# Graph layer: batch norm, 17-tap convolution, message passing and GRU gates

A Trainium2 kernel in Tile, and a series of changes to it. Each change is traced through the code, then its result is given.

The kernel processes 32 batches of 512 nodes with 256 features. It applies batch norm and a first projection, a 17-tap convolution done as 25 transformed products in each of seven groups, message passing over masked adjacency tiles, and GRU gates. Python generators in `streams` are advanced under a host-side time model (`now`, `dve.free`, `act.free`, `LAG`), which chooses the order in which instructions are traced and, in places such as `spread` after change 4, which of two forms is traced. Constants live in `const`, opened through `pool_of` with one slot for each tag, the tap transforms in `prep`, convolution operands and weights in `cv`, gate data in `late`, and the PSUM tiles are `ps_g`, `ps_c` (later `ps_c0` and `ps_c1`) and `ps_acc`. What orders the engines on the chip is the tracked dependencies between tile accesses and the release of slots, with DRAM tensors such as `HD`, `CD`, `ND_` and `WD` passing data between the stages.

## The inputs

The reference program's inputs, by name, type and shape:

~~~text
x: float32 [32, 512, 256]
adj: float32 [32, 512, 512]
L0_gnn_w_se: float32 [3, 256]
L0_gnn_b_se: float32 [3]
L0_gnn_conv1_w: float32 [256, 256, 1]
L0_gnn_bn1_g: float32 [256]
L0_gnn_bn1_b: float32 [256]
L0_gnn_bn1_m: float32 [256]
L0_gnn_bn1_v: float32 [256]
L0_gnn_conv2_w: float32 [256, 256, 17]
L0_gnn_bn2_g: float32 [256]
L0_gnn_bn2_b: float32 [256]
L0_gnn_bn2_m: float32 [256]
L0_gnn_bn2_v: float32 [256]
L0_gnn_w_msg: float32 [256, 256]
L0_gnn_b_msg: float32 [256]
L0_gnn_w_ih: float32 [768, 512]
L0_gnn_b_ih: float32 [768]
L0_gnn_w_hh: float32 [768, 256]
L0_gnn_b_hh: float32 [768]
~~~

## The kernel

This version passes the check below. Parts that the changes do not touch are left out, as marked.

~~~python
from contextlib import ExitStack
import concourse.bass as bass
import concourse.tile as tile
from concourse import mybir
from concourse.masks import make_identity
from concourse._compat import with_exitstack
F32 = mybir.dt.float32
AF = mybir.ActivationFunctionType
ALU = mybir.AluOpType
PSUM = bass.MemoryType.PSUM
P = 128
EPS = 1e-5
TAPS = 17
PAD = 8
_VECS = [
    ("bn1_g", 2), ("bn1_b", 2), ("bn1_m", 2), ("bn1_v", 2),
    ("bn2_g", 2), ("bn2_b", 2), ("bn2_m", 2), ("bn2_v", 2),
    ("b_ih", 6), ("b_hh", 6),
]
_COL = {}
_NCOL = 0
for _n, _w in _VECS:
# ... lines 23 to 25 left out
G = 4
U = 29
Q = 18
STARTS = (0, 116, 252, 388, 523, 658, 793, 928)
NG = len(STARTS) - 1
UG = max(j - i for i, j in zip(STARTS, STARTS[1:]))
PER = (STARTS[-1] - STARTS[1]) / (NG - 1) / U
TURNED = 8
LEAD = 9
LONE = 6
HALF = 256
ORDER = (3, 0, 4, 2, 1)
GSCALE = (0.5, -0.5, -1.0 / 6.0, 1.0 / 6.0, 1.0)
# ... lines 39 to 54 left out
):
    nc = tc.nc
    B, N, D = x.shape
    NT = N // P
    ND = D // P
    NH, NZ, RV = ND * UG, 2 * ND * UG, ND * (UG + 1)
    def sizes(g):
        nu = STARTS[g + 1] - STARTS[g]
        return nu, ND * nu, 2 * ND * nu, ND * (nu + 1)
    now = 0.0
    LAG = 0.17
    BUSY = 0.5
    HAND = 0.04
    MADE, BORN = {}, {}
    def region(a):
        step = a.ap[0][0]
        size = 1 + sum((c - 1) * s for s, c in a.ap[1:])
        if a.tensor.name in ON_DRAM or step == 0:
            return 0, 1, a.offset, a.offset + size + step * (a.ap[0][1] - 1)
        p, f = divmod(a.offset, step)
        return p, p + a.ap[0][1], f, f + size
    def met(name, r):
        for k, end in MADE.get(name, {}).items():
            if k[0] < r[1] and r[0] < k[1] and k[2] < r[3] and r[2] < k[3]:
                yield k, end
    def released(name):
        return max([BORN.get(name, 0.0), *MADE.get(name, {}).values()])
    def done(*tiles):
        at = 0.0
        for a in tiles:
            for k, end in met(a.tensor.name, region(a)):
                if k[4]:
                    at = max(at, end + HAND)
        return at
# ... lines 89 to 109 left out
    class Pool:
        def __init__(self, pool, bufs, on_dram=False):
            self.pool, self.bufs, self.on_dram, self.rings = pool, bufs, on_dram, {}
            self.made, self.born = [], 0.0
        def tile(self, shape, dtype, **more):
            t = self.pool.tile(shape, dtype, **more)
            self.made.append(t.tensor.name)
            BORN[t.tensor.name] = self.born
            if self.on_dram:
                ON_DRAM.add(t.tensor.name)
            elif "name" in more:
                ring = self.rings.setdefault(more["name"], [])
                n = more.get("bufs", self.bufs)
                if len(ring) >= n:
                    BORN[t.tensor.name] = released(ring[-n]) + HAND
                ring.append(t.tensor.name)
            return t
        def over(self):
            return max(map(released, self.made)) + HAND
        def free(self, name, bufs=None):
            ring, n = self.rings.get(name, []), bufs or self.bufs
            return released(ring[-n]) + HAND if len(ring) >= n else 0.0
    ON_DRAM = set()
    def pool_of(where, name, bufs, **more):
        pool = where.enter_context(tc.tile_pool(name=name, bufs=bufs, **more))
        return Pool(pool, bufs, more.get("space") == bass.MemoryType.DRAM)
# ... lines 136 to 145 left out
    def elements(t):
        n = 1
        for k in t.shape[1:]:
            n *= k
        return n
    FLOW, LANES = [], {}
    class Engine:
        def __init__(self, name, engine, fixed, each, tail):
            self.name, self.engine, self.free = name, engine, 0.9
            self.fixed, self.each, self.tail = fixed, each, tail
        def dma_start(self, dst, src, **more):
            run = 4 * min(dst.ap[-1][1], src.ap[-1][1])
            name = "P" if self.name == "POOL" else "H"
            lanes = LANES.setdefault(name, [0.0] * 8)
            at = max(self.free, after("DMA", [dst], [src]), lanes[0])
            if name == "P":
                issue = 1.1 if run < 512 else 0.78 if run == 1024 else 0.55
            else:
                issue = 0.53 if run < 512 else 0.43 if run == 1024 else 0.37
            self.free = at + issue
            rate = 150e3 if run < 512 else 330e3
            flow = (self.free + 1.85, 4 * elements(dst) * dst.shape[0] / rate)
            FLOW.append(flow)
            FLOW.sort()
            del FLOW[:-96]
            end = 0.0
            for arrives, cost in FLOW:
                end = max(end, arrives) + cost
                if (arrives, cost) == flow:
                    break
            lanes.pop(0)
            lanes.append(end)
            note("DMA", [dst], [src], end)
            self.engine.dma_start(dst, src, **more)
            return end
# ... lines 181 to 195 left out
    def on_pe(out, ins, took):
        nonlocal now
        now = max(now, after("PE", [out], ins)) + took
        note("PE", [out], ins, now + 0.163)
    def matmul(ps, lhsT, rhs, **more):
        nonlocal narrow
        few = lhsT.shape[0] < 32
        on_pe(ps, [lhsT, rhs], (0.2675 if few else max(0.2145, 0.005 + elements(ps) / 600.0)) + 0.1 * (few != narrow))
        narrow = few
        nc.tensor.matmul(ps, lhsT, rhs, **more)
    def turn(ps, a):
        nonlocal narrow
        on_pe(ps, [a], 0.11 + 0.1 * narrow)
        narrow = False
        nc.tensor.transpose(ps, a, ident)
    def keep_warm(n):
        nonlocal now
        for _ in range(n):
            now += 0.11
            nc.tensor.transpose(unused[:, :P], ident, ident)
    def matmul_sum(ps, pairs):
        for i, (lhsT, rhs) in enumerate(pairs):
            matmul(ps, lhsT, rhs, start=(i == 0), stop=(i == len(pairs) - 1))
    def bank():
        return gps.tile([P, N], F32, name="ps_g")
    LATER = []
    def later(t, f):
        LATER.append((t, f))
        LATER.sort(key=lambda e: e[0])
    def settle():
        while LATER:
            LATER.pop(0)[1]()
    STORES = []
    def store_at(t, dst, src):
        todo = [lambda: pool.dma_start(dst, src)]
        def run():
            if todo:
                todo.pop()()
        STORES.append(run)
        later(t, run)
    def settle_stores():
        while STORES:
            STORES.pop(0)()
    XS, HT, HB, HR, HR_AT, HG, XN, XR = {}, {}, {}, {}, {}, {}, {}, {}
    NORMS, NORM_AT = {}, {}
    HD = {b: dram.tile([P, ND, N], F32, name=f"hd{b}") for b in range(B)}
    XD_ = {b: dram.tile([N, D], F32, name=f"xd{b}") for b in range(TURNED, B)}
    CD = {b: dram.tile([P, ND, N], F32, name=f"cd{b}") for b in range(B)}
    ND_ = {(b, d): dram.tile([P, N], F32, name=f"nd{b}_{d}") for b in range(B) for d in range(ND)}
    begun = told = 0
    def fetch(b, xs=None):
        XS[b] = front.tile([P, NT, D], F32, name="x_sb", bufs=2) if xs is None else xs
        step = NT // 2 if b == 0 else NT
        for c in range(0, NT, step):
            sp.dma_start(
                XS[b][:, c : c + step], x[b].rearrange("(c p) d -> p c d", p=P)[:, c : c + step]
            )
    def load(b, xs=None):
        if b not in XS:
            fetch(b, xs)
        NORMS[b] = norm(b)
        NORM_AT[b] = done(XS[b])
    def load_row(b):
        if b not in HR:
            settle_stores()
            HR[b] = front.tile([P, ND, N], F32, name="hT", bufs=2)
            sp.dma_start(HR[b], HD[b])
            HR_AT[b] = done(HR[b])
    def load_graph(b):
        if b < B and b not in HG and begun > b:
            settle_stores()
            HG[b] = front.tile([P, ND, N], F32, name="hTg", bufs=1)
            sp.dma_start(HG[b], HD[b])
    def load_gates(b):
        if b >= B or b in HB:
            return
        settle_stores()
        HB[b] = late.tile([P, ND, N], F32, name="hTb", bufs=2)
        sp.dma_start(HB[b], HD[b])
        HB_AT[b] = done(HB[b])
    def load_conv(b):
        if b < B and b not in XC and evacuated.get(b, 1e9) <= now:
            XC[b] = late.tile([P, ND, N], F32, name="xconv", bufs=2)
            sp.dma_start(XC[b], CD[b])
            XC_AT[b] = done(XC[b])
    def residual(b):
        if b not in XC or b in RES or now < max(XC_AT.get(b, 1e9), HB_AT.get(b, 1e9)):
            return
        dve.tensor_tensor(XC[b], XC[b], HB[b], op=ALU.add)
        RES[b] = 1e9
        def relu():
            act.activation(XC[b], XC[b], AF.Relu)
            RES[b] = act.free + LAG
        later(dve.free + 0.3, relu)
    def load_sums(b, d):
        if b < B and (b, d) not in XN:
            settle_stores()
            XN[b, d] = late.tile([P, N], F32, name="xnb", bufs=2)
            sp.dma_start(XN[b, d], ND_[b, d])
            XN_AT[b] = max(XN_AT.get(b, 0.0), done(XN[b, d]))
    fetch(0)
    fetch(1)
    vec = const.tile([P, _NCOL], F32, name="vec")
    sp.dma_start(vec, vecs)
    w1 = const.tile([P, ND, D], F32, name="w1")
    sp.dma_start(w1, conv1_w)
    prep_ctx = ExitStack()
    prep = pool_of(prep_ctx, "prep", 1)
    wraw = prep.tile([P, ND, 2, 3, 3, D], F32, name="wraw")
    pool.memset(wraw[:, :, 0, 0, 0, :], 0.0)
    wflat = wraw.rearrange("p i a b c o -> p i (a b c) o")
    wmsg = const.tile([P, ND, D + 3], F32, name="wmsg")
    bmsg = const.tile([P, D + 3], F32, name="bmsg")
    ident = const.tile([P, P], F32, name="ident")
    make_identity(nc, ident)
    mhalf = const.tile([P, 4], F32, name="mhalf")
    pool.memset(mhalf, -0.5)
    def rsqrt(dst, var):
        n = dst.shape[-1]
        t = front.tile([P, 4], F32, name="veps")
        dve.tensor_scalar(t[:, :n], var, EPS, None, op0=ALU.add)
        pool.tensor_tensor(dst, t[:, :n], mhalf[:, :n], op=ALU.pow)
    def bn_affine(name):
        g, bb, m, v = (vec[:, _COL[f"{name}_{k}"] : _COL[f"{name}_{k}"] + ND] for k in "gbmv")
        sc = const.tile([P, ND], F32, name=f"{name}_scale")
        sh = const.tile([P, ND], F32, name=f"{name}_shift")
        rs = front.tile([P, ND], F32, name="bn_rs", bufs=1)
        rsqrt(rs, v)
        dve.tensor_tensor(sc, g, rs, op=ALU.mult)
        t = front.tile([P, ND], F32, name="bn_t", bufs=1)
        dve.tensor_tensor(t, m, sc, op=ALU.mult)
        dve.tensor_tensor(sh, bb, t, op=ALU.subtract)
        return sc, sh
    h1 = const.tile([P, Q * RV], F32, name="h1")
    def input_of(g):
        return h1[:, : Q * sizes(g)[3]].rearrange("p (q i v) -> p q i v", q=Q, i=ND)
    def zeros(g):
        at = input_of(g)
        for b in range(B + 1):
            v = U * b - STARTS[g]
            if 0 <= v <= sizes(g)[0]:
                pool.memset(at[:, : Q if v == sizes(g)[0] else LEAD, :, v : v + 1], 0.0)
                if v > 0:
                    pool.memset(at[:, Q - 1 : Q, :, v - 1 : v], 0.0)
    zeros(0)
    class Graphs:
        def __init__(self):
            self.masks, self.asked = {}, 0
            self.aug = front.tile([P, NT, 5], F32, name="aug", bufs=1)
            self.augr = front.tile([P, NT, 4, 32], F32, name="augr", bufs=1)
            self.augl = front.tile([P, NT, 32], F32, name="augl", bufs=1)
# ... lines 347 to 349 left out
            self.left = front.tile([P, P], F32, name="left", bufs=1)
            self.right = front.tile([P, N], F32, name="right", bufs=1)
        def ask(self, more):
            for k in range(self.asked, min(self.asked + more, NT * B)):
                b, c = k // NT, k % NT
                m = self.masks[b, c] = front.tile([P, N], F32, name="m_sb", bufs=4)
                rows = adj[b].rearrange("(k i) m -> i k m", i=32)
                if b < TURNED:
                    sp.dma_start(m, adj[b, c * P : (c + 1) * P, :])
                for g in range(P // 32 if b >= TURNED else 0):
                    at = c * P + 32 * g
                    sp.dma_start(
# ... lines 362 to 364 left out
                self.asked = k + 1
    gr = Graphs()
    def norm(b):
        xs = XS[b]
        st = front.tile([P, NT, 6], F32, name="st")
        mv = front.tile([P, NT, 2], F32, name="mv")
        rstd = front.tile([P, NT], F32, name="rstd")
        shift = front.tile([P, NT], F32, name="shift")
# ... lines 373 to 400 left out
    def norm_t(b, d):
        xn = XS[b]
        if d == 0:
            settle_stores()
            HT[b] = front.tile([P, ND, N], F32, name="hT", bufs=2)
# ... lines 406 to 441 left out
        def get(k, some=n):
            return src[:, k : k + 3 * some - 2 : 3, :]
# ... lines 444 to 452 left out
        def less2(dst, a, b):
            dve.scalar_tensor_tensor(dst, a, -2.0, b, op0=ALU.mult, op1=ALU.add)
# ... lines 455 to 478 left out
    def phases(name, n, rv, bufs):
        t = cv.tile([P, n * RV], F32, name=name, bufs=bufs)
        return t[:, : n * rv].rearrange("p (q e) -> p q e", e=rv)
    def operands(g):
        rv = sizes(g)[3]
        h = h1[:, : Q * rv].rearrange("p (q e) -> p q e", q=Q)
        for x1 in fives(h, 6, rv, lambda: phases("x1", 6, rv, 2), again=True):
            yield None
            if x1 is not None:
                yield from fives(x1, 2, rv, lambda: phases("x2", 2, rv, 6))
    def ends(x2, rv):
# ... lines 490 to 496 left out
    WD = [dram.tile([P, 3, ND, D], F32, name=f"wd{n}") for n in range(25)]
# ... lines 498 to 507 left out
        yield t
        s = t if inplace else new()
        dve.scalar_tensor_tensor(s, get(1), 2.0, t, op0=ALU.mult, op1=ALU.add)
        yield s
    WS, W_AT = [], []
    RING = 6
    PLAIN = 1
    FIRST_FAST = 1
    W_BASE, taken = [], 0
    def new_w():
        nonlocal taken
        taken += 1
        return cv.tile([P, ND, D], F32, name="w", bufs=RING)
    def weights_first():
        outer = [
            taps_of(
                lambda k, i=i: wraw[:, i, :, :, k, :],
                lambda i=i: prep.tile([P, 2, 3, D], F32, name=f"g{i}", bufs=1),
                True,
# ... lines 527 to 529 left out
        for j1 in ORDER:
# ... lines 531 to 534 left out
            inner = [
                taps_of(
                    lambda k, i=i: g[i][:, :, k, :],
                    lambda i=i: prep.tile([P, 2, D], F32, name=f"gg{i}", bufs=2),
                    False,
                )
                for i in range(ND)
            ]
            for j2 in ORDER:
# ... lines 544 to 550 left out
                for k in range(2):
                    for i in range(ND):
                        act.activation(
                            w[k][:, i, :], gg[i][:, k, :], AF.Copy, scale=GSCALE[j1] * GSCALE[j2]
                        )
                    act.dma_start(WD[len(WS)][:, k], w[k])
                WS.append(w)
                W_AT.append(act.free + LAG)
                yield 0.0
    def weights_again():
# ... lines 561 to 570 left out
    again = weights_again()
    def load_weights(done):
        while len(WS) >= 25 and taken < done + RING and next(again, 0) is None:
            pass
# ... lines 575 to 583 left out
    SUMS = []
# ... lines 585 to 587 left out
    def sum_all(to=1e9):
        nonlocal summed_to
        while SUMS and summed_to < to:
            summed_to += 1
            SUMS.pop(0)[1]()
    def summed(g):
# ... lines 594 to 596 left out
        def columns(name, **more):
            return cv.tile([P, NZ], F32, name=name, **more)[:, :nz]
        def add(dst, a, b, op=ALU.add):
            SUMS.append((sums_at, lambda: dve.tensor_tensor(dst, a, b, op=op)))
        def onto(f, z, op=ALU.add):
            SUMS.append((
                sums_at, lambda: dve.tensor_tensor(y[:, :, f], y[:, :, f], z, op=op)
            ))
        def more(dst, a, k, b, op=ALU.add):
            SUMS.append((
                sums_at, lambda: dve.scalar_tensor_tensor(dst, a, k, b, op0=ALU.mult, op1=op)
            ))
# ... lines 609 to 619 left out
        for j1 in ORDER:
# ... lines 621 to 627 left out
            z = cv.tile([P, 3 * NZ], F32, name="z")[:, : 3 * nz].rearrange("p (e n) -> p e n", e=3)
# ... lines 629 to 645 left out
            if j1 == 3:
                def first(z=z):
                    nonlocal y
                    y = cv.tile([P, 9 * NZ], F32, name="y")[:, : 9 * nz].rearrange("p (e f n) -> p e f n", e=3, f=3)
# ... lines 650 to 663 left out
    EVAC, PARTS = [], []
    def batches(g):
        return range(STARTS[g] // U, (STARTS[g + 1] - 1) // U + 1)
    def evacuate():
        t, y, g, b, o = EVAC[0]
        if now < t or act.free > now + 0.9 or len(PARTS) > 1 and now < PARTS[-2]:
            return False
        EVAC.pop(0)
        nu, nh, _, _ = sizes(g)
        v0 = U * b - STARTS[g]
        first, last = max(0, -v0), min(U, nu - v0)
        c = o * nu + v0 + first
        ys = y.rearrange("p e f (h n) -> p (e f) h n", h=2)
        if g == 0 and b < 2:
            if o == 0:
                XC[b] = late.tile([P, ND, N], F32, name="xconv", bufs=2)
# ... lines 680 to 687 left out
            if o == ND - 1:
                evacuated[b] = XC_AT[b] = act.free + LAG
            return True
        part = late.tile([P, Q * U], F32, name="part", bufs=2)[:, : Q * (last - first)]
# ... lines 692 to 696 left out
        PARTS.append(1e9)
        mine = len(PARTS) - 1
        n0, n1 = Q * first, min(Q * last, N)
        def leaves():
            PARTS[mine] = pool.dma_start(CD[b][:, o, n0:n1], part[:, : n1 - n0])
            if o == ND - 1 and last == U:
                evacuated[b] = PARTS[mine]
        later(act.free + 0.2, leaves)
        return True
    AHEAD = 3
    HB_AT, XN_AT, gating = {}, {}, 0
    XC, XC_AT, RES, evacuated = {}, {}, {}, {}
    X2, X_AT, XD = [], [], {}
    at_product = 0
    wide = in_product = exp_waits = False
    pair = None
    freed, made, made_at, bank_at = -1, 0, 0.0, 0.0
    def all_operands():
        for g in range(NG):
            yield from operands(g)
    xs = all_operands()
    def operand_some():
        nonlocal freed
        if len(X2) >= min(at_product + 1 + AHEAD, 25 * NG) or len(X2) >= 25 * made:
            return False
        if len(X2) == 25 * (made - 1) and now < made_at:
            return False
        got = next(xs)
        if got is not None:
            X2.append(got)
            X_AT.append(dve.free + LAG)
            if len(X2) % 25 == 21:
                freed = len(X2) // 25
        return True
    prepare, prepare_at = weights_first(), 26.0
    def prepare_some():
        nonlocal prepare_at
        if len(WS) >= 25 or len(WS) >= at_product + 3 or now < prepare_at or act.free > now + BUSY:
            return False
        prepare_at = next(prepare)
        return True
    def convolution():
        nonlocal at_product, cps, wide, in_product, pair
        def product(ps, *terms, clear=(True, True)):
            for o in range(ND):
                pairs = [
# ... lines 743 to 746 left out
                for n, (lhsT, rhs) in enumerate(pairs):
                    matmul(
                        ps[:, o * nu : (o + 1) * nu], lhsT, rhs,
                        start=(n == 0 and clear[o]), stop=(n == len(pairs) - 1),
                        skip_group_check=True,
                    )
        done = None
        def hand():
            nonlocal done, in_product
            in_product = False
            if done is not None:
                got, done = done, None
                sums.send(got)
        for g in range(NG):
# ... lines 761 to 763 left out
            if g == 1:
                first_ctx.close()
                cps = pool_of(ctx, "cps2", 1, space=PSUM)
                pair = [cps.tile([P, N], F32, name=f"ps_c{k}") for k in range(2)]
                matmul(pair[1][:, :NH], ident, h1[:, :NH], start=True, stop=True)
                wide = True
            for n in range(25):
                at_product = m = 25 * g + n
                if n == 6:
                    yield lambda: not EVAC
                load_weights(W_BASE[m] if m < len(W_BASE) else taken)
                if m == 24:
                    yield lambda: len(WS) >= 25
                if late is None and len(WS) >= 25 and prep.over() <= now + 1.0:
                    late_pools()
                yield lambda: len(X2) > m and len(WS) > m
                if 25 <= m + 1 < 50 and W_AT[m + 1] <= now:
                    third_weight(m + 1)
                for k in (m, m + 1):
                    if 25 <= k < len(X2) and k not in XD and k % 25 != LONE:
                        XD[k] = ends(X2[k], sizes(k // 25)[3])
                        X_AT[k] = dve.free + LAG
                yield max(X_AT[m], W_AT[m], bank_at if g > 0 else 0.0)
                if exp_waits:
                    yield lambda: not exp_waits
                    yield bank_at
                if 25 <= m < 50:
                    third_weight(m)
                    yield W_AT[m]
                w, x2 = WS[m], X2[m]
                if g == 0:
                    ps = cps.tile([P, N], F32, name="ps_c")[:, :nz]
# ... lines 796 to 800 left out
                else:
                    in_product = True
                    ps = [bank_[:, :nh] for bank_ in pair]
                    if n == LONE:
                        for k in range(2):
                            product(ps[k], (1, x2[:, 1 - k, :], k), clear=(True, False))
                    else:
                        product(ps[0], (2, x2[:, 1, :], 0), clear=(True, False))
                        act.activation(ps[1], ps[0], AF.Copy)
                        yield act.free + LAG
                        load_weights(W_BASE[m] + 1)
                        for k in range(2):
                            product(ps[k], (k, XD[m][:, k, :], 0), clear=(False, False))
                        del XD[m]
                WS[m] = X2[m] = None
                done = ps if g > 0 else [ps]
                if g > 0:
                    later(now + 0.3, hand)
                at_product = m + 1
                yield now
                if g > 0:
                    yield lambda: done is None
            hand()
    def late_pools():
        nonlocal late, wih, whh, wsum, tsum
        prep_ctx.close()
        late = pool_of(ctx, "late", 1)
        late.born = prep.over()
        whh = late.tile([P, ND, 3 * D], F32, name="whh")
        wih = late.tile([P, 2 * ND, 3 * D], F32, name="wih")
        sp.dma_start(whh, w_hh)
        sp.dma_start(wih, w_ih)
        wsum = late.tile([P, 2, 3, D], F32, name="wsum")
        tsum = [
            [late.tile([P, n, HALF], F32, name=f"t{k}_{j}") for j, n in enumerate((2, 1, 1))]
            for k in range(2)
        ]
# ... lines 838 to 847 left out
    OPEN, NEW, NEW_DONE, NEW_B, MIXED = 0, [], [], [FIRST_FAST], [0, 0]
    UPDATED, LEFT = [0, 0], [0]
    T_AT, T_STEP = {}, {}
    sums_free = [FIRST_FAST, FIRST_FAST]
    def data_sums(b):
        step = T_STEP.get(b, 0)
        if step == 6 or b >= B - PLAIN or sums_free[step > 3] != b:
            return
        n, k = divmod(step, 2)
# ... lines 857 to 872 left out
    def messages(b, msg, c):
        ps = bank()[:, : D + 3]
        matmul_sum(ps, [(HG[b][:, i, c * P : (c + 1) * P], wmsg[:, i, :]) for i in range(ND)])
        dve.tensor_tensor(msg[:, c, :], ps[:, :D], bmsg[:, :D], op=ALU.add)
        dve.tensor_tensor(gr.aug[:, c, :3], ps[:, D:], bmsg[:, D:], op=ALU.add)
        if c % 2:
            m = msg[:, c - 1 : c + 1, :]
            later(dve.free + 0.3, lambda: act.activation(m, m, AF.Relu))
    def factors():
        aug, augl = gr.aug, gr.augl
        sq = front.tile([P, NT, 3], F32, name="sq", bufs=1)
# ... lines 884 to 899 left out
    def kernel_exp(at):
        nonlocal exp_waits
        exp_waits = False
        if not wide:
            extra = acc.tile([P, N], F32, name="ps_acc")
# ... lines 905 to 915 left out
    def masked(b, at, c):
        if (b, c) not in gr.masks:
            gr.ask(NT * b + c + 1 - gr.asked)
        if b < TURNED:
            m, ps = gr.masks.pop((b, c)), bank()
            for k in range(NT):
                turn(ps[:, k * P : (k + 1) * P], m[:, k * P : (k + 1) * P])
            part = at[:, :, c * P : (c + 1) * P]
            dve.tensor_tensor(part, ps.rearrange("p (k n) -> p k n", k=NT), part, op=ALU.mult)
            later(now + 1.0, lambda: gr.ask(1))
            return
        dve.transpose(gr.right, gr.masks.pop((b, c)))
        if c > 0:
            gr.ask(1)
        dve.tensor_tensor(at[:, c, :], gr.right, at[:, c, :], op=ALU.mult)
    def gather(b, msg, at, d):
        ps = bank()
        matmul_sum(ps, [(msg[:, c, d * P : (d + 1) * P], at[:, c, :]) for c in range(NT)])
        sums = gr.right if d == 0 else at[:, 0, :]
        act.activation(sums, ps, AF.Copy)
        store_at(act.free + 0.4, ND_[b, d], sums)
    XB = x.rearrange("b (k i) d -> b i k d", i=32)
    OB = out.rearrange("b (k i) d -> b i k d", i=32)
# ... lines 939 to 945 left out
    def load_res(b, o):
        if (b, o) not in XR:
            XR[b, o] = late.tile([P, Q * U], F32, name="part", bufs=2)[:, :N]
            blocks(XR[b, o], XB[b], o)
    def begin(b):
        nonlocal begun, turning
        if b >= TURNED:
# ... lines 953 to 962 left out
            HT[b] = front.tile([P, ND, N], F32, name="hT", bufs=2)
# ... lines 964 to 979 left out
        for d in range(ND):
            yield gps.free("ps_g")
            norm_t(b, d)
            if d == ND - 1:
                begun, turning = b + 1, False
                if b < 2 or b >= G:
                    load(b + (G if b < 2 else 2))
            yield now
    def rows(g, b):
        nonlocal made, made_at
        for o in range(ND):
            yield gps.free("ps_g")
            conv1(g, b, o)
            if o == ND - 1 and b == batches(g)[-1]:
                made, made_at = g + 1, act.free + LAG
            yield now
        HT.pop(b, None)
    def graph(b):
# ... lines 998 to 1001 left out
        elif b not in HG:
            load_graph(b)
        yield done(HG[b])
        msg = front.tile([P, NT, D], F32, name="msg", bufs=1)
        for c in range(NT):
            yield gps.free("ps_g")
            messages(b, msg, c)
        told = b + 1
        factors()
        yield max(dve.free + LAG, gps.free("ps_g"))
        load_graph(b + 1)
        factors_t()
        yield act.free + LAG
        settle_stores()
        at = front.tile([P, NT, N], F32, name="at", bufs=1)
        if in_product:
            exp_waits = True
            yield lambda: not in_product
            yield bank_at
        kernel_exp(at)
        yield act.free + 0.3
        for n in range(NT):
            if (b, n) in gr.masks:
                yield max(done(gr.masks[b, n]), gps.free("ps_g") if b < TURNED else 0.0)
            masked(b, at, n)
            if n < NT - 1:
                yield dve.free - 0.2
        settle()
        yield dve.free + LAG
        for d in range(ND):
            yield gps.free("ps_g")
            gather(b, msg, at, d)
            if d == 0 and b >= TURNED:
                gr.ask(1)
            yield now
    def gates(b):
# ... lines 1038 to 1050 left out
        def cols(o, g):
            return slice(g * D + o * P, g * D + (o + 1) * P)
        def products(ps, o, g, ks, then=None, of=None, clear=True):
            sources = ((whh, 0), (wih, 0), (wih, ND))
            of = of or ks
            for k in ks:
                w, at = sources[k]
                for i in range(ND):
                    matmul(
                        ps, w[:, at + i, cols(o, g)], hT[:, i, :] if k == 0 else x_in[2 * k - 2 + i],
                        start=(clear and k == of[0] and i == 0), stop=(k == of[-1] and i == ND - 1),
                        skip_group_check=True,
                    )
                if k == ks[-1] and then is not None:
                    then()
                if k == 2 and o == ND - 1 and g == 2:
                    for d in range(ND):
                        later(now + 2.0, lambda d=d: load_sums(b + 1, d))
                yield now
        def mix_next(r, ps_n, z, o, s):
# ... lines 1071 to 1076 left out
        def mix_last(r, z, o, s):
# ... lines 1078 to 1085 left out
            t = late.tile([P, N], F32, name="o_sb", bufs=1)
# ... lines 1087 to 1090 left out
        def leave(r, t, o):
            nonlocal OPEN
            OPEN -= 1
            dve.transpose(t, r)
            later(dve.free + 0.4, lambda: store(t, o, slice(0, N)))
        def is_last(o):
            return b == B - 1 and o == ND - 1
        def mix_ahead(z, o):
            load_res(b, o)
            y = XR[b, o]
            zh = late.tile([P, Q * U], F32, name="part", bufs=2)[:, :N]
            turned = late.tile([P, N], F32, name="o_sb", bufs=1)
# ... lines 1103 to 1141 left out
        def unit(o):
            r = z = None
            def reset():
# ... lines 1145 to 1149 left out
                r = late.tile([P, N], F32, name="r", bufs=2)
# ... lines 1151 to 1153 left out
            def hidden_half(ps_h, s=slice(0, N)):
                act.activation(
                    ps_h[:, s], ps_h[:, s], AF.Identity, bias=bn[:, o : o + 1], scale=0.5
                )
# ... lines 1158 to 1167 left out
            def reset_later(ps_h, s=slice(0, N)):
                halves.append((ps_h, s))
                later(act.free + 0.3, reset_hidden)
            def update():
# ... lines 1172 to 1175 left out
                z = late.tile([P, N], F32, name="z")
                act.activation(
                    z, ps_z, AF.Tanh, bias=brz[:, ND + o : ND + o + 1], scale=0.5
                )
            def mix(ps_n, s=slice(0, N)):
                nonlocal OPEN
                OPEN += 1
                MIXED[1] += not fast
                later(now + 0.3, lambda r=r, z=z, o=o: mix_next(r, ps_n, z, o, s))
            if fast:
                if o == 0:
                    if b == FIRST_FAST:
                        weight_sums()
                    if RES.get(b, 1e9) > now:
                        yield from some_new(4)
                        yield lambda: RES.get(b, 1e9) < 1e9
                        yield RES[b]
                lo, hi = slice(0, HALF), slice(HALF, N)
                sources = ((whh, hT), (wih, XC[b]))
                def term(ps, weight, data, begin=False, end=False):
                    for k, (w, t) in enumerate(sources):
                        matmul(
                            ps, weight(k, w), data(k, t),
                            start=(begin and k == 0), stop=(end and k == 1), skip_group_check=True,
                        )
                def given(i, g):
                    return lambda k, w: w[:, i, cols(o, g)]
                def summed_w(j):
                    return lambda k, w: wsum[:, k, j, o * P : (o + 1) * P]
                def part_of(i, s):
                    return lambda k, t: t[:, i, s]
                def summed_t(j):
                    at, n = ((0, 0), (0, 1), (1, 0), (2, 0))[j]
                    return lambda k, t: tsum[k][at][:, n]
                def hidden(ps, i):
                    matmul(
                        ps, whh[:, i, cols(o, 2)], hT[:, i, :],
                        start=(i == 0), stop=(i == ND - 1), skip_group_check=True,
                    )
                    if i == ND - 1:
                        hidden_half(ps)
                    yield now
                def spread(ps):
                    dve.tensor_tensor(ps[:, hi], ps_z[:, lo], fifth, op=ALU.add)
                    return dve.free + LAG
                ps_r = acc.tile([P, N], F32, name="ps_acc")
                term(ps_r[:, lo], given(0, 0), part_of(0, lo), begin=True)
                if UPDATED[0] < UPDATED[1]:
                    yield now + 0.5
                    if UPDATED[0] < UPDATED[1]:
                        settle()
                ps_z = acc.tile([P, N], F32, name="ps_acc")
                act.activation(ps_z[:, lo], ps_r[:, lo], AF.Copy)
                copy_at = act.free + LAG
                yield now
                yield from some_new(4 if o == 0 else 2)
# ... lines 1232 to 1237 left out
                yield copy_at
                term(ps_r[:, hi], summed_w(0), summed_t(0))
                term(ps_r[:, lo], given(1, 0), part_of(1, lo))
                term(ps_z[:, lo], summed_w(1), summed_t(2))
                fifth = late.tile([P, HALF], F32, name="fifth")
                act.activation(fifth, ps_r[:, hi], AF.Copy)
                r_at = spread(ps_r)
                yield now
                ps_h = None
                if o == 0 and MIXED[0] == MIXED[1]:
                    ps_h = acc.tile([P, N], F32, name="ps_acc")
                    yield from hidden(ps_h, 0)
                    yield from hidden(ps_h, 1)
                yield from some_new(4)
                yield r_at
                term(ps_z[:, lo], given(0, 1), summed_t(1))
                if o == ND - 1:
                    sums_free[0] = b + 1
                z_at = spread(ps_z)
                yield now
                term(ps_r[:, hi], summed_w(2), part_of(1, hi))
                yield XN_AT[b]
                yield from products(ps_r, o, 0, (2,), reset, clear=False)
                if ps_h is None:
                    if MIXED[0] < MIXED[1]:
                        yield now + 0.5
                        if MIXED[0] < MIXED[1]:
                            settle()
                    ps_h = acc.tile([P, N], F32, name="ps_acc")
# ... lines 1267 to 1269 left out
                if o == 0:
                    yield lambda: (b, 2) in T_AT
                    yield T_AT[b, 2]
                yield z_at
                term(ps_z[:, lo], given(1, 1), summed_t(3))
                if o == ND - 1:
                    sums_free[1] = b + 1
                yield now
                UPDATED[1] += 1
                yield from products(ps_z, o, 1, (2,), update, clear=False)
                if o == 0:
                    load_gates(b + 1)
                def new(k, i, end, ps_h=ps_h, o=o):
                    matmul(
                        ps_h, wih[:, k * ND + i, cols(o, 2)], x_in[2 * k + i],
                        start=False, stop=end, skip_group_check=True,
                    )
                order = (0, 1) if o == 0 else (1, 0)
# ... lines 1288 to 1296 left out
            if not fast:
                ps_r = acc.tile([P, N], F32, name="ps_acc")
                ps_h = None
                yield from products(ps_r, o, 0, (0,), of=(0, 2))
                if o == 0:
                    ps_h = acc.tile([P, N], F32, name="ps_acc")
                    yield from products(ps_h, o, 2, (0,), lambda: hidden_half(ps_h))
                    yield lambda: RES.get(b, 1e9) < 1e9
                    yield RES[b]
                    x_in.extend([XC[b][:, i, :] for i in range(ND)] + [XN[b, d] for d in range(ND)])
                yield from products(ps_r, o, 0, (1, 2), reset, (0, 2))
                if ps_h is None and not is_last(o):
                    ps_h = acc.tile([P, N], F32, name="ps_acc")
                    yield from products(ps_h, o, 2, (0,), lambda: hidden_half(ps_h))
                if ps_h is not None:
                    reset_later(ps_h)
                else:
                    parts = []
                    for s in (slice(0, N - P), slice(N - P, N)):
                        ps = acc.tile([P, N], F32, name="ps_acc")
# ... lines 1317 to 1325 left out
                ps_z = acc.tile([P, N], F32, name="ps_acc")
# ... lines 1327 to 1357 left out
    def norm_ahead():
        for b in list(NORMS)[:2]:
            if (b < G or told >= b - 3) and norm_some(b):
                return True
        return False
# ... lines 1363 to 1395 left out
    def all_graphs():
        for b in range(B):
            yield from graph(b)
    def all_begins():
        for b in range(G, B):
            yield lambda: b in XS and not rows_wait
            yield from begin(b)
    rows_wait = turning = False
    def all_rows():
        nonlocal rows_wait
        for b in range(G):
            yield from begin(b)
            yield act.free + LAG
            yield from rows(0, b)
        for g in range(1, NG):
            for b in batches(g):
# ... lines 1412 to 1419 left out
                if b + 1 in batches(g) and b + 1 < begun:
                    later(max(now + 2.5, front.free("hT", 2) - 0.5), lambda b=b: load_row(b + 1))
                yield HR_AT[b]
                yield from rows(g, b)
                del HR[b]
                rows_wait = b + 1 in HR
    def all_gates():
        yield lambda: late is not None
        for b in range(B):
            yield from gates(b)
# ... lines 1430 to 1439 left out
    unused, waits = acc.tile([P, N], F32, name="ps_acc"), 0
    now = max(5.0, done(ident))
    keep_warm(16)
    load(0)
    while 0 in NORMS:
        NORM_AT[0] = next(NORMS[0], -1.0)
        if NORM_AT[0] < 0.0:
            del NORMS[0]
    bn1_sc, bn1_sh = bn_affine("bn1")
    bn2_sc, bn2_sh = bn_affine("bn2")
    brz = const.tile([P, 2 * ND], F32, name="brz")
    dve.tensor_tensor(
        brz, vec[:, _COL["b_ih"] : _COL["b_ih"] + 2 * ND], vec[:, _COL["b_hh"] : _COL["b_hh"] + 2 * ND],
        op=ALU.add,
    )
    dve.tensor_scalar(brz, brz, 0.5, None, op0=ALU.mult)
    bn = const.tile([P, ND], F32, name="bn")
    dve.tensor_scalar(
        bn, vec[:, _COL["b_hh"] + 2 * ND : _COL["b_hh"] + 3 * ND], 0.5, None, op0=ALU.mult
    )
    NORM_AT[0] = act.free + LAG
    load(1)
    spare = cv.tile([P, 9 * NZ], F32, name="y")
    for b in (2, 3):
        at = (b - 2) * NT * D
        load(b, spare[:, at : at + NT * D].rearrange("p (c d) -> p c d", d=D))
    sp.dma_start(wmsg[:, :, :D], w_msg)
    sp.dma_start(wmsg[:, :, D:], w_se)
    sp.dma_start(bmsg[:, :D], b_msg.to_broadcast([P, D]))
    sp.dma_start(bmsg[:, D:], b_se.rearrange("k o -> o k").to_broadcast([P, 3]))
    for c in range(ND):
        for k0, k1 in ((0, 9), (9, TAPS)):
            sp.dma_start(wflat[:, c, k0 + 1 : k1 + 1, :], conv2_w[:, c, k0:k1, :])
    gr.ask(4)
    while streams:
        names = [k for k in streams if hold[k] is None or hold[k]()]
        able = [k for k in names if ready[k] <= now]
        if not able:
# ... lines 1478 to 1487 left out
        got = next(streams[name][0], None)
        if got is None:
            del streams[name]
        elif callable(got):
# ... lines 1492 to 1494 left out
        if name == "conv":
            clock[name] = at_product / 25 - max(0, at_product - 25 * (NG - 1)) * 0.004
        elif got is not None:
            clock[name] += (now - began) / streams[name][1]
        fill()
_OUT = ((32, 512, 256), "float32")
_L = "L0_gnn_"
def _rows(a):
    import numpy as _np
    a = _np.asarray(a)
    return _np.ascontiguousarray(a.reshape((-1, P) + a.shape[1:]).swapaxes(0, 1))
def kernel(**inputs):
# ... lines 1507 to 1528 left out
    for name, a in sent.items():
        a = _np.ascontiguousarray(a)
        arrays[f"in_{name}_dram"] = a
        args.append(nc.dram_tensor(f"in_{name}_dram", a.shape, _mybir.dt.from_np(a.dtype), kind="ExternalInput").ap())
    shape, dtype = _OUT
    args.append(nc.dram_tensor("out_0_dram", shape, _mybir.dt.from_np(_np.dtype(dtype)), kind="ExternalOutput").ap())
# ... lines 1535 to 1539 left out
~~~

## The check

Each version is built for the chip and then run in the instruction-level simulator with its race detector on. The run must end, and the outputs must be finite and agree with the reference within bounds. A version can fail by a data race (a PSUM bank conflict among them), a semaphore race, a deadlock, NaN or inf, wrong values, a read of memory that it has not written, or a refusal by the build. The simulator fills memory that was never written with NaN and refuses most reads of bytes that still belong to an earlier tile. Tile gives a tile its slot at its first write; tiles of one tag take their slots in the order in which the code first writes them, while other ready work may be reordered; a deadlock over slots is found when the kernel is built.

## Change 1, to the kernel above

~~~diff
--- before.py
+++ after.py
@@ -511,7 +511,7 @@
         yield s
     WS, W_AT = [], []
     RING = 6
-    PLAIN = 1
+    PLAIN = 7
     FIRST_FAST = 1
     W_BASE, taken = [], 0
     def new_w():
@@ -703,7 +703,7 @@
                 evacuated[b] = PARTS[mine]
         later(act.free + 0.2, leaves)
         return True
-    AHEAD = 3
+    AHEAD, SOON = 3, -1
     HB_AT, XN_AT, gating = {}, {}, 0
     XC, XC_AT, RES, evacuated = {}, {}, {}, {}
     X2, X_AT, XD = [], [], {}
@@ -1022,7 +1022,7 @@
         yield act.free + 0.3
         for n in range(NT):
             if (b, n) in gr.masks:
-                yield max(done(gr.masks[b, n]), gps.free("ps_g") if b < TURNED else 0.0)
+                yield done(gr.masks[b, n])
             masked(b, at, n)
             if n < NT - 1:
                 yield dve.free - 0.2
@@ -1215,9 +1215,21 @@
                     if i == ND - 1:
                         hidden_half(ps)
                     yield now
-                def spread(ps):
-                    dve.tensor_tensor(ps[:, hi], ps_z[:, lo], fifth, op=ALU.add)
-                    return dve.free + LAG
+                def spread(ps, k):
+                    if dve.free < now + SOON:
+                        yield max(now, fifth_at)
+                        dve.tensor_tensor(ps[:, hi], ps_z[:, lo], fifth, op=ALU.add)
+                        return dve.free + 0.3
+                    yield now
+                    act.activation(ps[:, hi], ps_z[:, lo], AF.Copy)
+                    owed.add(k)
+                    return act.free + LAG
+                def settle_owed(ps, k, then):
+                    if k not in owed:
+                        then()
+                        return
+                    dve.tensor_tensor(ps[:, hi], ps[:, hi], fifth, op=ALU.add)
+                    later(dve.free + 0.2, then)
                 ps_r = acc.tile([P, N], F32, name="ps_acc")
                 term(ps_r[:, lo], given(0, 0), part_of(0, lo), begin=True)
                 if UPDATED[0] < UPDATED[1]:
@@ -1241,8 +1253,9 @@
                 term(ps_z[:, lo], summed_w(1), summed_t(2))
                 fifth = late.tile([P, HALF], F32, name="fifth")
                 act.activation(fifth, ps_r[:, hi], AF.Copy)
-                r_at = spread(ps_r)
-                yield now
+                fifth_at = act.free + 0.3
+                owed = set()
+                r_at = yield from spread(ps_r, 0)
                 ps_h = None
                 if o == 0 and MIXED[0] == MIXED[1]:
                     ps_h = acc.tile([P, N], F32, name="ps_acc")
@@ -1253,11 +1266,10 @@
                 term(ps_z[:, lo], given(0, 1), summed_t(1))
                 if o == ND - 1:
                     sums_free[0] = b + 1
-                z_at = spread(ps_z)
-                yield now
+                z_at = yield from spread(ps_z, 1)
                 term(ps_r[:, hi], summed_w(2), part_of(1, hi))
                 yield XN_AT[b]
-                yield from products(ps_r, o, 0, (2,), reset, clear=False)
+                yield from products(ps_r, o, 0, (2,), lambda: settle_owed(ps_r, 0, reset), clear=False)
                 if ps_h is None:
                     if MIXED[0] < MIXED[1]:
                         yield now + 0.5
@@ -1276,7 +1288,7 @@
                     sums_free[1] = b + 1
                 yield now
                 UPDATED[1] += 1
-                yield from products(ps_z, o, 1, (2,), update, clear=False)
+                yield from products(ps_z, o, 1, (2,), lambda: settle_owed(ps_z, 1, update), clear=False)
                 if o == 0:
                     load_gates(b + 1)
                 def new(k, i, end, ps_h=ps_h, o=o):
@@ -1447,13 +1459,13 @@
             del NORMS[0]
     bn1_sc, bn1_sh = bn_affine("bn1")
     bn2_sc, bn2_sh = bn_affine("bn2")
-    brz = const.tile([P, 2 * ND], F32, name="brz")
+    brz = const.tile([P, 2 * ND], F32)
     dve.tensor_tensor(
         brz, vec[:, _COL["b_ih"] : _COL["b_ih"] + 2 * ND], vec[:, _COL["b_hh"] : _COL["b_hh"] + 2 * ND],
         op=ALU.add,
     )
     dve.tensor_scalar(brz, brz, 0.5, None, op0=ALU.mult)
-    bn = const.tile([P, ND], F32, name="bn")
+    bn = const.tile([P, ND], F32)
     dve.tensor_scalar(
         bn, vec[:, _COL["b_hh"] + 2 * ND : _COL["b_hh"] + 3 * ND], 0.5, None, op0=ALU.mult
     )
~~~

The change sets `PLAIN` to 7, lets `spread` copy on the scalar engine and leave `fifth` to `settle_owed`, shortens the wait before `masked`, and drops the names of `brz` and `bn`. Two things are to be checked: whether `r` and `z` are set by deferred `reset` and `update` before `reset_hidden` and `mix` take them, and whether `brz` and `bn`, unnamed through `Pool.tile`, hold separate slots in `const`.

`settle_owed` is the callback of the last products. With `k` in `owed` it adds `fifth` on the vector engine and queues `then` by `later(dve.free + 0.2, then)`; otherwise it calls `then()` at once. `reset_later` queues `reset_hidden` in the same time-sorted `LATER`, and a unit that finds `UPDATED[0] < UPDATED[1]` twice calls `settle()`. This is Python order inside `gates`, and none of it requests a tile of `const`, so it does not decide the second place.

`Pool.tile` runs `t = self.pool.tile(shape, dtype, **more)`. Without a `name`, the tag is that variable's name, so `brz` and `bn` are both `t`, and `const` gives a tag one slot. `brz` is written first and keeps the slot until its last reader; the `bias=brz[...]` in `update` recurs unit after unit.

The `dve.tensor_scalar` that first writes `bn` waits for that release. `hidden_half` reads `bn` for each `ps_h`, a one-bank `ps_acc` tile. Under `tc.manual_schedule()` the vector engine keeps its written order, so the vector work traced after this write of `bn` stands behind it, the activations of later `update` calls can never be placed, and `brz` never leaves.

Verdict: it deadlocks.

Result: the version deadlocked.

~~~text
DeadlockException: Deadlock detected!
Tile t_359 (needed by I-360, InstTensorScalarPtr from kernel.py::191) is waiting for a slot of tag 't' (without tag= or offset=, a tile's tag is its name) of pool 'const' (bufs=1); all of that tag's slots are held by t_356.
Tile ps_g_458 (needed by I-459, InstMatmult from kernel.py::205) is waiting for a slot of tag 'ps_g' (without tag= or offset=, a tile's tag is its name) of pool 'gps' (bufs=3); all of that tag's slots are held by ps_g_427, ps_g_432, ps_g_446.
Tile x_sb_496 (needed by I-497, InstDMACopy from kernel.py::179) is waiting for a slot of tag 'x_sb' (without tag= or offset=, a tile's tag is its name) of pool 'front' (bufs=2); all of that tag's slots are held by x_sb_232, x_sb_395.
[cut]
~~~

## Change 2, to the kernel above

~~~diff
--- before.py
+++ after.py
@@ -295,20 +295,20 @@
             XN_AT[b] = max(XN_AT.get(b, 0.0), done(XN[b, d]))
     fetch(0)
     fetch(1)
-    vec = const.tile([P, _NCOL], F32, name="vec")
+    vec = const.tile([P, _NCOL], F32)
     sp.dma_start(vec, vecs)
-    w1 = const.tile([P, ND, D], F32, name="w1")
+    w1 = const.tile([P, ND, D], F32)
     sp.dma_start(w1, conv1_w)
     prep_ctx = ExitStack()
     prep = pool_of(prep_ctx, "prep", 1)
-    wraw = prep.tile([P, ND, 2, 3, 3, D], F32, name="wraw")
+    wraw = prep.tile([P, ND, 2, 3, 3, D], F32)
     pool.memset(wraw[:, :, 0, 0, 0, :], 0.0)
     wflat = wraw.rearrange("p i a b c o -> p i (a b c) o")
-    wmsg = const.tile([P, ND, D + 3], F32, name="wmsg")
-    bmsg = const.tile([P, D + 3], F32, name="bmsg")
-    ident = const.tile([P, P], F32, name="ident")
+    wmsg = const.tile([P, ND, D + 3], F32)
+    bmsg = const.tile([P, D + 3], F32)
+    ident = const.tile([P, P], F32)
     make_identity(nc, ident)
-    mhalf = const.tile([P, 4], F32, name="mhalf")
+    mhalf = const.tile([P, 4], F32)
     pool.memset(mhalf, -0.5)
     def rsqrt(dst, var):
         n = dst.shape[-1]
~~~

The change drops the `name` argument from six tiles of `const` and from `wraw` in `prep`, all requested through the wrapper `Pool.tile`. Two things are to be checked: whether `vec`, `w1`, `wmsg`, `bmsg`, `ident` and `mhalf` each get a slot of their own in `const`, and whether `wraw` shares no slot with another tile of `prep` while its taps are still read.

`Pool.tile` assigns every request to one variable, `t = self.pool.tile(shape, dtype, **more)`. A tile without a `name` takes its tag from that variable, so all six constants have tag `t` in `const`, where a tag has one slot. Their first writes come in this order: the load of `vec`, the load of `w1`, `make_identity(nc, ident)`, the memset of `mhalf`, then `wmsg` and `bmsg`.

`vec` takes the slot, and the load of `w1` waits for its release, which depends on every reader. One reader in `bn_affine` is `dve.tensor_tensor(sc, g, rs, op=ALU.mult)`, with `g` a slice of `vec`. Its `rs` comes from `rsqrt`, whose `pool.tensor_tensor` reads `mhalf`. `mhalf` needs the same slot and stands behind `w1` and `ident`. So `w1` waits for `vec`, `vec` for `mhalf`, and `mhalf` for `w1`: one slot, and the circle is closed.

`wraw` also becomes `t`, but tags belong to a pool, and the other printed requests from `prep` are named `g{i}` and `gg{i}`. It shares no slot with them. The circle in `const` alone stops the build.

Verdict: it deadlocks.

Result: the version deadlocked.

~~~text
DeadlockException: Deadlock detected!
Tile t_236 (needed by I-237, InstDMACopy from kernel.py::179) is waiting for a slot of tag 't' (without tag= or offset=, a tile's tag is its name) of pool 'const' (bufs=1); all of that tag's slots are held by t_234.
If the tiles on a line above must be live at the same time, raise bufs= for their tag or give some of them another tag.
  line 1535, in kernel: with _tile.TileContext(nc) as tc:
~~~

## Change 3, to the kernel above

~~~diff
--- before.py
+++ after.py
@@ -295,20 +295,20 @@
             XN_AT[b] = max(XN_AT.get(b, 0.0), done(XN[b, d]))
     fetch(0)
     fetch(1)
-    vec = const.tile([P, _NCOL], F32, name="vec")
+    vec = const.tile([P, _NCOL], F32)
     sp.dma_start(vec, vecs)
-    w1 = const.tile([P, ND, D], F32, name="w1")
+    w1 = const.tile([P, ND, D], F32)
     sp.dma_start(w1, conv1_w)
     prep_ctx = ExitStack()
     prep = pool_of(prep_ctx, "prep", 1)
-    wraw = prep.tile([P, ND, 2, 3, 3, D], F32, name="wraw")
+    wraw = prep.tile([P, ND, 2, 3, 3, D], F32)
     pool.memset(wraw[:, :, 0, 0, 0, :], 0.0)
     wflat = wraw.rearrange("p i a b c o -> p i (a b c) o")
-    wmsg = const.tile([P, ND, D + 3], F32, name="wmsg")
-    bmsg = const.tile([P, D + 3], F32, name="bmsg")
-    ident = const.tile([P, P], F32, name="ident")
+    wmsg = const.tile([P, ND, D + 3], F32)
+    bmsg = const.tile([P, D + 3], F32)
+    ident = const.tile([P, P], F32)
     make_identity(nc, ident)
-    mhalf = const.tile([P, 4], F32, name="mhalf")
+    mhalf = const.tile([P, 4], F32)
     pool.memset(mhalf, -0.5)
     def rsqrt(dst, var):
         n = dst.shape[-1]
@@ -326,7 +326,7 @@
         dve.tensor_tensor(t, m, sc, op=ALU.mult)
         dve.tensor_tensor(sh, bb, t, op=ALU.subtract)
         return sc, sh
-    h1 = const.tile([P, Q * RV], F32, name="h1")
+    h1 = const.tile([P, Q * RV], F32)
     def input_of(g):
         return h1[:, : Q * sizes(g)[3]].rearrange("p (q i v) -> p q i v", q=Q, i=ND)
     def zeros(g):
@@ -511,7 +511,7 @@
         yield s
     WS, W_AT = [], []
     RING = 6
-    PLAIN = 1
+    PLAIN = 7
     FIRST_FAST = 1
     W_BASE, taken = [], 0
     def new_w():
@@ -703,7 +703,7 @@
                 evacuated[b] = PARTS[mine]
         later(act.free + 0.2, leaves)
         return True
-    AHEAD = 3
+    AHEAD, SOON = 3, -1
     HB_AT, XN_AT, gating = {}, {}, 0
     XC, XC_AT, RES, evacuated = {}, {}, {}, {}
     X2, X_AT, XD = [], [], {}
@@ -1215,9 +1215,21 @@
                     if i == ND - 1:
                         hidden_half(ps)
                     yield now
-                def spread(ps):
-                    dve.tensor_tensor(ps[:, hi], ps_z[:, lo], fifth, op=ALU.add)
-                    return dve.free + LAG
+                def spread(ps, k):
+                    if dve.free < now + SOON:
+                        yield max(now, fifth_at)
+                        dve.tensor_tensor(ps[:, hi], ps_z[:, lo], fifth, op=ALU.add)
+                        return dve.free + 0.3
+                    yield now
+                    act.activation(ps[:, hi], ps_z[:, lo], AF.Copy)
+                    owed.add(k)
+                    return act.free + LAG
+                def settle_owed(ps, k, then):
+                    if k not in owed:
+                        then()
+                        return
+                    dve.tensor_tensor(ps[:, hi], ps[:, hi], fifth, op=ALU.add)
+                    later(dve.free + 0.2, then)
                 ps_r = acc.tile([P, N], F32, name="ps_acc")
                 term(ps_r[:, lo], given(0, 0), part_of(0, lo), begin=True)
                 if UPDATED[0] < UPDATED[1]:
@@ -1241,8 +1253,9 @@
                 term(ps_z[:, lo], summed_w(1), summed_t(2))
                 fifth = late.tile([P, HALF], F32, name="fifth")
                 act.activation(fifth, ps_r[:, hi], AF.Copy)
-                r_at = spread(ps_r)
-                yield now
+                fifth_at = act.free + 0.3
+                owed = set()
+                r_at = yield from spread(ps_r, 0)
                 ps_h = None
                 if o == 0 and MIXED[0] == MIXED[1]:
                     ps_h = acc.tile([P, N], F32, name="ps_acc")
@@ -1253,11 +1266,10 @@
                 term(ps_z[:, lo], given(0, 1), summed_t(1))
                 if o == ND - 1:
                     sums_free[0] = b + 1
-                z_at = spread(ps_z)
-                yield now
+                z_at = yield from spread(ps_z, 1)
                 term(ps_r[:, hi], summed_w(2), part_of(1, hi))
                 yield XN_AT[b]
-                yield from products(ps_r, o, 0, (2,), reset, clear=False)
+                yield from products(ps_r, o, 0, (2,), lambda: settle_owed(ps_r, 0, reset), clear=False)
                 if ps_h is None:
                     if MIXED[0] < MIXED[1]:
                         yield now + 0.5
@@ -1276,7 +1288,7 @@
                     sums_free[1] = b + 1
                 yield now
                 UPDATED[1] += 1
-                yield from products(ps_z, o, 1, (2,), update, clear=False)
+                yield from products(ps_z, o, 1, (2,), lambda: settle_owed(ps_z, 1, update), clear=False)
                 if o == 0:
                     load_gates(b + 1)
                 def new(k, i, end, ps_h=ps_h, o=o):
~~~

The change drops the names of seven `const` tiles and `wraw`, sets `PLAIN` to 7, and lets `spread` copy on the scalar engine with `settle_owed` adding `fifth` later. Two things are to be checked: whether `ps_r[:, hi]` and `ps_z[:, hi]` contain `fifth` exactly once before `reset` and `update` read them, and whether the unnamed tiles passing through `Pool.tile`, `h1` included, occupy separate slots in `const`.

`spread` has two branches. The add branch writes `ps_z[:, lo]` plus `fifth` into `ps[:, hi]` and leaves `owed` alone, so `settle_owed` goes straight to `then()`. The copy branch writes `ps_z[:, lo]` only and records `k`; `settle_owed` then adds `fifth` on the vector engine before it queues `then`. The indices match, 0 for `ps_r` and 1 for `ps_z`, and `owed` is a new set in each unit. Each branch adds `fifth` once, ahead of `reset` and `update`.

Inside `Pool.tile` the request is `t = self.pool.tile(shape, dtype, **more)`, so an unnamed tile has tag `t`. Seven tiles of `const` now share it, and `const` has one slot for a tag. `vec` is written first, then `w1`, `ident`, `mhalf`, and `h1` through `zeros(0)`.

The load of `w1` needs `vec` released. `bn_affine` reads `vec` in `dve.tensor_tensor(sc, g, rs, op=ALU.mult)`, `rs` is made by `rsqrt` from `mhalf`, and `mhalf` is queued for the slot behind `w1`. Each of the three waits for another, so `w1` never gets a slot, and `h1` is never reached.

Verdict: it deadlocks.

Result: the version deadlocked.

~~~text
DeadlockException: Deadlock detected!
Tile t_236 (needed by I-237, InstDMACopy from kernel.py::179) is waiting for a slot of tag 't' (without tag= or offset=, a tile's tag is its name) of pool 'const' (bufs=1); all of that tag's slots are held by t_234.
If the tiles on a line above must be live at the same time, raise bufs= for their tag or give some of them another tag.
  line 1547, in kernel: with _tile.TileContext(nc) as tc:
~~~

## Change 4, to the kernel above

This one passes the check and is taken as given; a later change starts from it.

~~~diff
--- before.py
+++ after.py
@@ -703,7 +703,7 @@
                 evacuated[b] = PARTS[mine]
         later(act.free + 0.2, leaves)
         return True
-    AHEAD = 3
+    AHEAD, SOON = 3, -1
     HB_AT, XN_AT, gating = {}, {}, 0
     XC, XC_AT, RES, evacuated = {}, {}, {}, {}
     X2, X_AT, XD = [], [], {}
@@ -1215,9 +1215,21 @@
                     if i == ND - 1:
                         hidden_half(ps)
                     yield now
-                def spread(ps):
-                    dve.tensor_tensor(ps[:, hi], ps_z[:, lo], fifth, op=ALU.add)
-                    return dve.free + LAG
+                def spread(ps, k):
+                    if dve.free < now + SOON:
+                        yield max(now, fifth_at)
+                        dve.tensor_tensor(ps[:, hi], ps_z[:, lo], fifth, op=ALU.add)
+                        return dve.free + 0.3
+                    yield now
+                    act.activation(ps[:, hi], ps_z[:, lo], AF.Copy)
+                    owed.add(k)
+                    return act.free + LAG
+                def settle_owed(ps, k, then):
+                    if k not in owed:
+                        then()
+                        return
+                    dve.tensor_tensor(ps[:, hi], ps[:, hi], fifth, op=ALU.add)
+                    later(dve.free + 0.2, then)
                 ps_r = acc.tile([P, N], F32, name="ps_acc")
                 term(ps_r[:, lo], given(0, 0), part_of(0, lo), begin=True)
                 if UPDATED[0] < UPDATED[1]:
@@ -1241,8 +1253,9 @@
                 term(ps_z[:, lo], summed_w(1), summed_t(2))
                 fifth = late.tile([P, HALF], F32, name="fifth")
                 act.activation(fifth, ps_r[:, hi], AF.Copy)
-                r_at = spread(ps_r)
-                yield now
+                fifth_at = act.free + 0.3
+                owed = set()
+                r_at = yield from spread(ps_r, 0)
                 ps_h = None
                 if o == 0 and MIXED[0] == MIXED[1]:
                     ps_h = acc.tile([P, N], F32, name="ps_acc")
@@ -1253,11 +1266,10 @@
                 term(ps_z[:, lo], given(0, 1), summed_t(1))
                 if o == ND - 1:
                     sums_free[0] = b + 1
-                z_at = spread(ps_z)
-                yield now
+                z_at = yield from spread(ps_z, 1)
                 term(ps_r[:, hi], summed_w(2), part_of(1, hi))
                 yield XN_AT[b]
-                yield from products(ps_r, o, 0, (2,), reset, clear=False)
+                yield from products(ps_r, o, 0, (2,), lambda: settle_owed(ps_r, 0, reset), clear=False)
                 if ps_h is None:
                     if MIXED[0] < MIXED[1]:
                         yield now + 0.5
@@ -1276,7 +1288,7 @@
                     sums_free[1] = b + 1
                 yield now
                 UPDATED[1] += 1
-                yield from products(ps_z, o, 1, (2,), update, clear=False)
+                yield from products(ps_z, o, 1, (2,), lambda: settle_owed(ps_z, 1, update), clear=False)
                 if o == 0:
                     load_gates(b + 1)
                 def new(k, i, end, ps_h=ps_h, o=o):
~~~

## Change 5, on top of change 4

This one passes the check and is taken as given; a later change starts from it.

~~~diff
--- before.py
+++ after.py
@@ -511,7 +511,7 @@
         yield s
     WS, W_AT = [], []
     RING = 6
-    PLAIN = 1
+    PLAIN = 7
     FIRST_FAST = 1
     W_BASE, taken = [], 0
     def new_w():
~~~

## Change 6, on top of change 5

~~~diff
--- before.py
+++ after.py
@@ -1288,7 +1288,7 @@
                     sums_free[1] = b + 1
                 yield now
                 UPDATED[1] += 1
-                yield from products(ps_z, o, 1, (2,), lambda: settle_owed(ps_z, 1, update), clear=False)
+                yield from products(ps_z, o, 1, (2,), update, clear=False)
                 if o == 0:
                     load_gates(b + 1)
                 def new(k, i, end, ps_h=ps_h, o=o):
~~~

The change passes `update` directly as the callback of the last products into `ps_z`, in place of the lambda that calls `settle_owed(ps_z, 1, update)`. Two things are to be checked: whether `ps_z[:, hi]` contains `fifth` when `update` reads it on either branch of `spread(ps_z, 1)`, and whether `z` is assigned by `update` before `mix` binds it.

`spread(ps_z, 1)` tests `dve.free < now + SOON`, with `SOON` at -1. When the vector engine has been free for more than 1 µs of model time, `ps_z[:, hi]` receives `ps_z[:, lo]` plus `fifth`. Otherwise the scalar engine copies `ps_z[:, lo]` alone and `owed` gains 1. The vector engine also carries `ends`, `SUMS`, `masked` and `residual`, so any such work within the last microsecond selects the copy.

After a copy, `term(ps_z[:, lo], given(1, 1), summed_t(3))` touches columns 0 to 255 only, and `products(ps_z, o, 1, (2,), update, clear=False)` adds products of `wih` and `x_in`. Neither contains `fifth`, the copy of `ps_r[:, hi]`. The version it starts from adds it in `settle_owed` for index 1; the one call left has index 0 and serves `ps_r`. `update` therefore applies `Tanh` to columns 256 to 511 with one term missing.

`products` calls `then()` straight after its last matmul, so `update` assigns `z` there, before this unit defines `new`. `mix` binds a real tile, but its upper half is a wrong update gate, which enters the output.

Verdict: it gives wrong values.

Result: the version gave wrong values.

~~~text
output 0 (32, 512, 256): relative error 5.414e-02 (under 2e-2 is asked for); farthest at (13, 271, 48): 6.381476402282715 for 3.632007598876953
~~~

## Change 7, to the kernel above

~~~diff
--- before.py
+++ after.py
@@ -774,7 +774,7 @@
                 load_weights(W_BASE[m] if m < len(W_BASE) else taken)
                 if m == 24:
                     yield lambda: len(WS) >= 25
-                if late is None and len(WS) >= 25 and prep.over() <= now + 1.0:
+                if late is None and len(WS) >= 25:
                     late_pools()
                 yield lambda: len(X2) > m and len(WS) > m
                 if 25 <= m + 1 < 50 and W_AT[m + 1] <= now:
@@ -825,7 +825,6 @@
         nonlocal late, wih, whh, wsum, tsum
         prep_ctx.close()
         late = pool_of(ctx, "late", 1)
-        late.born = prep.over()
         whh = late.tile([P, ND, 3 * D], F32, name="whh")
         wih = late.tile([P, 2 * ND, 3 * D], F32, name="wih")
         sp.dma_start(whh, w_hh)
~~~

The change opens the `late` pool as soon as 25 weights exist, without the test on `prep.over()`, and no longer sets `late.born`. Two things are to be checked: whether every read of `prep` tiles is traced before `prep_ctx.close()` and orders the first writes of `late` tiles, and whether the `whh` and `wih` loads on `sp` hold back nothing that the release of `prep` needs.

`weights_first` appends to `WS` once for each of the 5 × 5 pairs from `ORDER`, after the `act.activation` calls that read `gg`. `prepare_some` returns as soon as `len(WS) >= 25`, so no read of `wraw`, `g{i}` or `gg{i}` is traced after `prep_ctx.close()`. A tile's bytes pass on at its release, which depends on all its accessors, so first writes of `late` tiles wait for those reads. `prep.over()` and `late.born` are host-side times and make no such wait. At `m == 24` the stream yields until 25 weights exist, so `late` is open before that product.

`whh` and `wih` wait on `sp` for `prep`, and later loads there queue behind them. The release needs the `conv2_w` loads, traced before `while streams`, the vector work on the taps, and the scalar copies into `w`. The `w` ring has `RING = 6` slots, two per weight. `prepare_some` makes weight 24 only once `at_product` is at least 22, so product 21, the reader of the slots it takes, is already traced. None of these instructions takes a tile of `late` or a load traced after `late_pools`, so no circle forms.

Verdict: it passes the check.

Result: the version passed the check.
